# A change to a kernel

A Trainium2 kernel in Tile. Each change is traced through the code before it is run; then its result is given, and at the end why.

## The reference

~~~python
import numpy as np
import jax
import jax.numpy as jnp
def _softmax(x, axis=-1):
    return jax.nn.softmax(x, axis=axis)
def _gelu(x):
    return jax.nn.gelu(x, approximate=True)
def _silu(x):
    return jax.nn.silu(x)
def _sigmoid(x):
    return jax.nn.sigmoid(x)
def _layernorm(x, axis=-1, eps=1e-05):
    m = jnp.mean(x, axis=axis, keepdims=True)
    v = jnp.var(x, axis=axis, keepdims=True)
    return (x - m) / jnp.sqrt(v + eps)
def _scatter_add(tgt, idx, src, axis=0):
    return tgt.at[idx].add(src)
def _segment_sum(src, seg, n):
    return jax.ops.segment_sum(src, seg, n)
kernel_name = 'mk_gnn_resnorm_d1_gnn_r8_2c994b'
def setup_inputs(seed: int=0):
    np.random.seed(seed)
    _w = jnp.asarray
    def _rec_inputs():
        import jax
        import jax.numpy as jnp
        _gk = jax.random.key(seed)
        x = -0.0005121 + 1.001 * jax.random.normal(jax.random.fold_in(_gk, 1), (6250, 64), jnp.float32)
        _s = jax.random.randint(jax.random.fold_in(_gk, 2), (100000,), 0, 6250, jnp.int32)
        _d = jax.random.randint(jax.random.fold_in(_gk, 3), (100000,), 0, 6250, jnp.int32)
        _loop = jnp.arange(6250, dtype=jnp.int32)
        src = jnp.concatenate([_s, _d, _loop])
        dst = jnp.concatenate([_d, _s, _loop])
        _o = jnp.argsort(dst, stable=True)
        src = src[_o]
        dst = dst[_o]
        edge_attr_64 = 0.000189758 + 1.00013 * jax.random.normal(jax.random.fold_in(_gk, 12), (206250, 64), jnp.float32)
        return (x, src, dst, edge_attr_64)
    x, src, dst, edge_attr_64 = _rec_inputs()
    def _L0_gnn_setup():
        import jax, jax.numpy as jnp
        import numpy as np
        N_NODES = 6250
        N_EDGES = 100000
        IN_NODE = 64
        IN_EDGE = 64
        HIDDEN = 128
        OUT_NODE = 64
        def _linear_params(key, fan_in, fan_out):
            k1, k2 = jax.random.split(key)
            bound = 1.0 / np.sqrt(fan_in)
            W = jax.random.uniform(k1, (fan_out, fan_in), jnp.float32, -bound, bound)
            b = jax.random.uniform(k2, (fan_out,), jnp.float32, -bound, bound)
            return (W, b)
        key = jax.random.key(seed)
        ks = jax.random.split(key, 10)
        src_node_features = jax.random.normal(ks[0], (N_NODES, IN_NODE), jnp.float32)
        edge_index = jax.random.randint(ks[1], (2, N_EDGES), 0, N_NODES, dtype=jnp.int32).astype(jnp.int64)
        edge_attr = jax.random.normal(ks[2], (N_EDGES, IN_EDGE), jnp.float32)
        u = jax.random.normal(ks[3], (1, 16), jnp.float32)
        batch = jnp.zeros((N_NODES,), jnp.int64)
        W1a, b1a = _linear_params(ks[4], IN_NODE + IN_EDGE, HIDDEN)
        W1b, b1b = _linear_params(ks[5], HIDDEN, OUT_NODE)
        W2a, b2a = _linear_params(ks[6], IN_NODE + OUT_NODE, HIDDEN)
        W2b, b2b = _linear_params(ks[7], HIDDEN, OUT_NODE)
        Wr, br = _linear_params(ks[8], OUT_NODE + IN_NODE, OUT_NODE)
        return {'src_node_features': src_node_features, 'edge_index': edge_index, 'edge_attr': edge_attr, 'u': u, 'batch': batch, 'W1a': W1a, 'b1a': b1a, 'W1b': W1b, 'b1b': b1b, 'W2a': W2a, 'b2a': b2a, 'W2b': W2b, 'b2b': b2b, 'Wr': Wr, 'br': br}
    _L0_gnn_all = _L0_gnn_setup()
    _L0_gnn_in = {k: v for k, v in _L0_gnn_all.items() if k in ('u', 'W1a', 'b1a', 'W1b', 'b1b', 'W2a', 'b2a', 'W2b', 'b2b', 'Wr', 'br')}
    del _L0_gnn_all
    return {'x': x, 'src': src, 'dst': dst, 'edge_attr_64': edge_attr_64, 'L0_gnn_u': _L0_gnn_in['u'], 'L0_gnn_W1a': _L0_gnn_in['W1a'], 'L0_gnn_b1a': _L0_gnn_in['b1a'], 'L0_gnn_W1b': _L0_gnn_in['W1b'], 'L0_gnn_b1b': _L0_gnn_in['b1b'], 'L0_gnn_W2a': _L0_gnn_in['W2a'], 'L0_gnn_b2a': _L0_gnn_in['b2a'], 'L0_gnn_W2b': _L0_gnn_in['W2b'], 'L0_gnn_b2b': _L0_gnn_in['b2b'], 'L0_gnn_Wr': _L0_gnn_in['Wr'], 'L0_gnn_br': _L0_gnn_in['br']}
def reference(x, src, dst, edge_attr_64, L0_gnn_u, L0_gnn_W1a, L0_gnn_b1a, L0_gnn_W1b, L0_gnn_b1b, L0_gnn_W2a, L0_gnn_b2a, L0_gnn_W2b, L0_gnn_b2b, L0_gnn_Wr, L0_gnn_br):
    import jax
    import jax.numpy as jnp
    def _L0_gnn_ref(src_node_features, edge_index, edge_attr, u, batch, W1a, b1a, W1b, b1b, W2a, b2a, W2b, b2b, Wr, br):
        import jax, jax.numpy as jnp
        import numpy as np
        N_NODES = 6250
        N_EDGES = 100000
        IN_NODE = 64
        IN_EDGE = 64
        HIDDEN = 128
        OUT_NODE = 64
        def _linear_params(key, fan_in, fan_out):
            k1, k2 = jax.random.split(key)
            bound = 1.0 / np.sqrt(fan_in)
            W = jax.random.uniform(k1, (fan_out, fan_in), jnp.float32, -bound, bound)
            b = jax.random.uniform(k2, (fan_out,), jnp.float32, -bound, bound)
            return (W, b)
        n_nodes = src_node_features.shape[0]
        row, col = (edge_index[0], edge_index[1])
        msg = jnp.concatenate([src_node_features[col], edge_attr], axis=1)
        h = jax.nn.relu(msg @ W1a.T + b1a)
        h = h @ W1b.T + b1b
        sums = jax.ops.segment_sum(h, row, num_segments=n_nodes)
        counts = jax.ops.segment_sum(jnp.ones((h.shape[0],), h.dtype), row, num_segments=n_nodes)
        agg = sums / jnp.maximum(counts, 1.0)[:, None]
        z = jnp.concatenate([src_node_features, agg], axis=1)
        z = jax.nn.relu(z @ W2a.T + b2a)
        z = z @ W2b.T + b2b
        out = jnp.concatenate([z, src_node_features], axis=1) @ Wr.T + br
        return out
    edge_index = jnp.stack([src, dst])
    batch0 = jnp.zeros((6250,), jnp.int32)
    x = _layernorm(x + _L0_gnn_ref(x, edge_index, edge_attr_64, L0_gnn_u, batch0, L0_gnn_W1a, L0_gnn_b1a, L0_gnn_W1b, L0_gnn_b1b, L0_gnn_W2a, L0_gnn_b2a, L0_gnn_W2b, L0_gnn_b2b, L0_gnn_Wr, L0_gnn_br), axis=-1)
    return x
_drawn_inputs = setup_inputs
def setup_inputs(seed=0):
    import zlib
    import numpy as np
    out = dict(_drawn_inputs(seed))
    spreads = {}
    factors = {'edge_attr_64': 8.0,
     'L0_gnn_W1a': 8.0,
     'L0_gnn_b1a': 30.821,
     'L0_gnn_W1b': 8.0,
     'L0_gnn_b1b': 58.172,
     'L0_gnn_b2a': 28.271,
     'L0_gnn_b2b': 11.011,
     'L0_gnn_br': 4.291}
    for name, (base, spread) in spreads.items():
        noise = np.random.default_rng([zlib.crc32(name.encode()), seed]).standard_normal(out[name].shape)
        drawn = base * np.exp(spread * noise) if base else spread * noise
        out[name] = jnp.asarray(drawn.astype(out[name].dtype))
    for name, factor in factors.items():
        out[name] = (out[name] * factor).astype(out[name].dtype)
    return out
~~~

## The kernel

This version passes the check below. Parts that the changes do not touch are left out, as marked.

~~~python
from contextlib import ExitStack
import concourse.bass as bass
import concourse.tile as tile
from concourse import mybir
from concourse._compat import with_exitstack
from concourse.masks import make_identity
F32 = mybir.dt.float32
BF16 = mybir.dt.bfloat16
I32 = mybir.dt.int32
U16 = mybir.dt.uint16
AF = mybir.ActivationFunctionType
ALU = mybir.AluOpType
# ... lines 13 to 39 left out
):
# ... lines 41 to 44 left out
    NT = E // P
# ... lines 46 to 69 left out
    before = const.tile([P, P], F32, name="before")
    nc.vector.tensor_scalar(before, diff_i, 0.0, None, op0=ALU.is_gt)
# ... lines 72 to 207 left out
    ):
# ... lines 209 to 232 left out
        def scatter(idx, data):
# ... lines 234 to 239 left out
            tc.declare_no_dep(s.ins, group="slots", reason="each slot is written once")
# ... lines 241 to 311 left out
                    nc.tensor.matmul(ps[:, r, :], oh[:, r, j, :], rt[:, r, j, : D + 1], start=True, stop=True)
                if was is None:
                    nc.vector.tensor_copy(acc[:, :, j, :], ps)
                else:
                    for r in range(RUNS):
                        t = r * RUN + t0 + j
                        nc.vector.scalar_tensor_tensor(
                            acc[:, r, j, :], was[:, r, :], keep[:, t : t + 1], ps[:, r, :],
                            op0=ALU.mult, op1=ALU.add,
                        )
                was = acc[:, :, j, :]
            nc.scalar.dma_start(sums_v[:, :, t0 : t0 + RED, :], acc)
        nc.vector.tensor_copy(ends_at, was)
    with (
        tc.tile_pool(name="node1", bufs=1) as n1,
        tc.tile_pool(name="nw", bufs=3) as nw,
        tc.tile_pool(name="nw_ps", bufs=2, space=PSUM) as nps,
    ):
        for b in range(NB):
            nc.gpsimd.indirect_dma_start(
                out=agg[:, b, :],
                out_offset=None,
                in_=sums,
                in_offset=bass.IndirectOffsetOnAxis(ap=lastidx[:, b : b + 1], axis=0),
            )
        for r in range(RUNS - 1):
            part = n1.tile([P, NB, D + 1], F32, name="part")
            nc.vector.tensor_tensor(
                part,
                ends_at[:, r : r + 1, :].to_broadcast([P, NB, D + 1]),
                cross[:, r, :, None].to_broadcast([P, NB, D + 1]),
                op=ALU.mult,
            )
            nc.vector.tensor_add(agg, agg, part)
        xb = n1.tile([P, NB, D], F32, name="xb")
        nc.vector.tensor_add(xb, zin[:, :, :D], br_t[:, None, :].to_broadcast([P, NB, D]))
        rc = n1.tile([P, NB], F32, name="rc")
        y = n1.tile([P, NB, D], F32, name="y")
        mv = n1.tile([P, NB, 2], F32, name="mv")
        for b0 in range(0, NB, SUB):
            n = min(SUB, NB - b0)
            bs = slice(b0, b0 + n)
            nc.vector.tensor_scalar(rc[:, bs], agg[:, bs, D], 1.0, None, op0=ALU.max)
            nc.vector.reciprocal(rc[:, bs], rc[:, bs])
            nc.vector.tensor_tensor(
                zin[:, bs, D:], agg[:, bs, :D], rc[:, bs, None].to_broadcast([P, n, D]), op=ALU.mult
            )
            tr = nps.tile([P, SUB * P], F32, name="ntr")
            for j in range(n):
                nc.tensor.transpose(tr[:, j * P : (j + 1) * P], zin[:, b0 + j, :], ident)
            zT = nw.tile([P, SUB * P], F32, name="zT")
            nc.vector.tensor_copy(zT[:, : n * P], tr[:, : n * P])
            p1 = nps.tile([P, SUB * P], F32, name="np1")
            nc.tensor.matmul(p1[:, : n * P], w2a_t, zT[:, : n * P], start=True, stop=True)
            z1 = nw.tile([P, SUB * P], F32, name="z1")
            nc.scalar.activation(z1[:, : n * P], p1[:, : n * P], AF.Relu, bias=b2a_t)
            p2 = nps.tile([D, SUB * P], F32, name="np2")
            nc.tensor.matmul(p2[:, : n * P], w2b_t, z1[:, : n * P], start=True, stop=True)
            z2 = nw.tile([D, SUB * P], F32, name="z2")
            nc.scalar.activation(z2[:, : n * P], p2[:, : n * P], AF.Identity, bias=b2b_t)
            p3 = nps.tile([P, SUB, D], F32, name="np3")
            for j in range(n):
                js = slice(j * P, (j + 1) * P)
                nc.tensor.matmul(p3[:, j, :], z2[:, js], wrz_t, start=True, stop=False)
                nc.tensor.matmul(p3[:, j, :], zT[:D, js], wrx_t, start=False, stop=True)
            nc.vector.tensor_add(y[:, bs, :], p3[:, :n, :], xb[:, bs, :])
            st = nw.tile([P, SUB, 6], F32, name="st")
            for j in range(n):
                nc.vector.bn_stats(st[:, j, :], y[:, b0 + j, :])
                nc.vector.bn_aggr(mv[:, b0 + j, :], st[:, j, :])
        rstd = n1.tile([P, NB], F32, name="rstd")
        nc.scalar.activation(rstd, mv[:, :, 1], AF.Sqrt, bias=eps)
        nc.vector.reciprocal(rstd, rstd)
        for b in range(NB):
            nc.vector.tensor_scalar(
                y[:, b, :], y[:, b, :], mv[:, b, 0:1], rstd[:, b : b + 1], op0=ALU.subtract, op1=ALU.mult
            )
        nc.sync.dma_start(out[: NF * P].rearrange("(b p) f -> p b f", p=P), y[:, :NF, :])
        nc.sync.dma_start(out[NF * P :], y[:REM, NF, :])
NG = 13
# ... lines 392 to 398 stand in the diff
BIG = 2.0**20
LATE = 4
BUFS = 3
RD = 6
# ... lines 403 to 409 stand in the diff
REST = 336
AT = (5, 12)
FAR = -1000.0
def order_of(ngr):
    return [i * STEP % ngr for i in range(ngr)]
@with_exitstack
def fast_path(
    ctx: ExitStack,
    tc: tile.TileContext,
    flag: bass.AP,
    xT: bass.AP,
    srcT: bass.AP,
    dst: bass.AP,
    first: bass.AP,
    edgeT: bass.AP,
    w1b: bass.AP,
    w2b: bass.AP,
    w1aT: bass.AP,
    b1a: bass.AP,
    w1bT: bass.AP,
    b1b: bass.AP,
    w2aT: bass.AP,
    b2a: bass.AP,
    w2bT: bass.AP,
    b2b: bass.AP,
    wrT: bass.AP,
    br: bass.AP,
    out: bass.AP,
):
    nc = tc.nc
    D, N = xT.shape
    H = w1aT.shape[1]
    NT = srcT.shape[1]
    E = NT * P
    NB = N // P + 1
    NGR = NT // NG
    REM = N - (NB - 1) * P
    NE = len(EPOCHS)
    W = H + 2
    BLK = NG
    HALF = -(-NB // 2)
    T = BLK + 1
    order = order_of(NGR)
    assert NT % NG == 0 and NGR == sum(EPOCHS) and HEAD % BLK == 0 and sorted(order) == list(range(NGR))
    class Epoch:
        pass
    class Step:
        def __init__(self, epoch, at, lo, hi):
            self.epoch, self.at, self.lo, self.hi = epoch, at, lo, hi
    def by_bin(of_bin, of_rest):
        return [of_bin] * (NB - 1) + [of_rest]
    def edges_of(b, n):
        nodes = min(N, (b + 1) * P) - b * P
        mean = n * BLK * P * nodes * (1 / N - 1 / E)
        return nodes, mean, SPREAD * mean**0.5
    def low_of(b, n):
        _, mean, dev = edges_of(b, n)
        return max(0, int(mean - dev)) // P
    epochs, at_blk = [], 0
    for e, n in enumerate(EPOCHS):
        ep_ = Epoch()
        ep_.first, ep_.end = at_blk, at_blk + n
        at_blk += n
        taken = order[ep_.first : ep_.end]
        def top_of(b):
            nodes, mean, dev = edges_of(b, n)
            own = [
                min((g + 1) * N / NGR, b * P + nodes) - max(g * N / NGR, b * P)
                for g in taken
            ]
            own = sum(v for v in own if v > 0)
            rest = E % N if b == NB - 1 and NGR - 1 in taken else 0
            return -(-int(mean + own + rest + dev + 2 * SPREAD) // P)
        ep_.cap = by_bin(max(top_of(b) for b in range(NB - 1)), top_of(NB - 1))
        ep_.low = by_bin(low_of(0, n), low_of(NB - 1, n))
        ep_.steps, lo = [], by_bin(0, 0)
        for t in FULL if e == 0 else ():
            at = next(k for k in range(n) if low_of(0, k) >= t)
            hi_ = by_bin(t, low_of(NB - 1, at))
            ep_.steps.append(Step(ep_, at, lo, hi_))
            lo = hi_
        assert all(a <= b for a, b in zip(lo, ep_.low))
        ep_.steps.append(Step(ep_, ep_.end, lo, ep_.cap))
        epochs.append(ep_)
    steps = [st for ep_ in epochs for st in ep_.steps]
    PADT = max(c - l for ep_ in epochs[:BUFS] for c, l in zip(ep_.cap, ep_.low))
    STRIDE = max(epochs[0].cap) * P
    for e, ep_ in enumerate(epochs[BUFS:]):
        assert all(a >= b for a, b in zip(epochs[e % BUFS].cap, ep_.cap))
    const = ctx.enter_context(tc.tile_pool(name="fconst", bufs=1))
    dram = ctx.enter_context(tc.tile_pool(name="fdram", bufs=1, space=DRAM))
    buffers = [dram.tile([NB * STRIDE, W], F32, name=f"rows{i}") for i in range(BUFS)]
    for e, ep_ in enumerate(epochs):
        ep_.rows = buffers[e % BUFS]
    relt = dram.tile([NGR, NG * P], BF16, name="relt")
    ytab = dram.tile([NB * P, H], F32, name="ytab")
    by_edge = ctx.enter_context(ExitStack())
    ep = by_edge.enter_context(tc.tile_pool(name="fedge", bufs=1))
    base_i = const.tile([1, NGR], I32, name="base_i")
    nc.sync.dma_start(base_i, first.rearrange("(o g) -> o g", o=1))
    rt_all = ep.tile([P, READS, RD * W], F32, name="rt")
    rts = [rt_all[:, i, :].rearrange("p (t f) -> p t f", f=W) for i in range(READS)]
    def lent(i, n):
        return rt_all.rearrange("p i f -> p (i f)")[:, i : i + n]
    src_i = lent(0, NT).bitcast(I32)
    nc.sync.dma_start(src_i[:, :HEAD], srcT[:, :HEAD])
    near_i = const.tile([P, NEAR], I32, name="near_i")
    nc.sync.dma_start(near_i[D:, :], first[:NEAR].rearrange("(o g) -> o g", o=1).to_broadcast([WIN, NEAR]))
    def load(ap, name):
        t = const.tile(list(ap.shape), F32, name=name)
        nc.sync.dma_start(t, ap)
        return t
    def column(ap, name):
        t = const.tile([ap.shape[0], 1], F32, name=name)
        nc.sync.dma_start(t, ap.rearrange("(p o) -> p o", o=1))
        return t
# ... lines 526 to 532 stand in the diff
    zT = const.tile([P, NB * P], F32, name="zT")
    near = lent(2 * NT + NG * P * 3 // 2, NEAR * WIN).rearrange("p (g w) -> p g w", w=WIN)
    nc.vector.memset(zT[:D, N:], 0.0)
    iota_i = const.tile([P, P], I32, name="iota_i")
    nc.gpsimd.iota(iota_i, pattern=[[1, P]], base=0, channel_multiplier=0)
    diff_i = const.tile([P, P], I32, name="diff_i")
    nc.gpsimd.iota(diff_i, pattern=[[1, P]], base=0, channel_multiplier=-1)
    eye_b = const.tile([P, P], F32, name="eye_b")
    nc.vector.tensor_scalar(eye_b, diff_i, 0.0, BIG, op0=ALU.is_equal, op1=ALU.mult)
    ones = const.tile([P, P], F32, name="ones")
    nc.vector.memset(ones, 1.0)
    part_i = const.tile([P, 1], I32, name="part_i")
    nc.gpsimd.iota(part_i, pattern=[[0, 1]], base=0, channel_multiplier=1)
    part_f = const.tile([P, 1], F32, name="part_f")
    nc.vector.tensor_copy(part_f, part_i)
    nc.gpsimd.memset(near[: D + 1], 1.0)
    for e, ep_ in enumerate(epochs):
        ep_.tot = const.tile([P, 2 * HALF], F32, name=f"tot{e}")
    win_i = const.tile([1, NGR], I32, name="win_i")
    nc.vector.tensor_scalar(win_i, base_i, float(N - WIN), None, op0=ALU.min)
    hi = ep.tile([P, NT], BF16, name="hi")
    lo = ep.tile([P, NT], BF16, name="lo")
    rowidx = ep.tile([P, NT], I32, name="rowidx")
    def bins(c0, c1):
        tmp_i = lent(NT, NT)[:, c0:c1].bitcast(I32)
        nc.vector.tensor_scalar(tmp_i, src_i[:, c0:c1], 7, None, op0=ALU.arith_shift_right)
        nc.vector.tensor_copy(hi[:, c0:c1], tmp_i)
        nc.vector.tensor_scalar(tmp_i, src_i[:, c0:c1], P - 1, None, op0=ALU.bitwise_and)
        nc.scalar.copy(lo[:, c0:c1], tmp_i)
    ident = const.tile([P, P], F32, name="ident")
    make_identity(nc, ident)
    padrow = const.tile([P, PADT * W], F32, name="padrow")
    nc.gpsimd.memset(padrow, 0.0)
    eps = const.tile([P, 1], F32, name="eps")
    nc.gpsimd.memset(eps, EPS)
    part = const.tile([P, NB, H + 1], F32, name="part")
    with (
        tc.tile_pool(name="orow", bufs=1) as op,
        tc.tile_pool(name="oh", bufs=3) as ohp,
        tc.tile_pool(name="node", bufs=4) as nodep,
        tc.tile_pool(name="cps", bufs=1, space=PSUM) as cpp,
        tc.tile_pool(name="slotp", bufs=1, space=PSUM) as slpp,
        tc.tile_pool(name="sps", bufs=2, space=PSUM) as spp,
        tc.tile_pool(name="hps", bufs=3, space=PSUM) as hp,
    ):
        by_slot = ctx.enter_context(ExitStack())
        rp = by_slot.enter_context(tc.tile_pool(name="rhs", bufs=1))
        slp = by_slot.enter_context(tc.tile_pool(name="slot", bufs=2))
        slp1 = by_slot.enter_context(tc.tile_pool(name="slot1", bufs=1))
        rest = const.tile([P, REST], F32, name="rest")
        orows = [op.tile([P, BLK, W], F32, name=f"orow{i}") for i in range(ROWS)]
        for r in orows:
            nc.gpsimd.memset(r[:, :, H], 1.0)
        rhss = [rp.tile([P, NG * P], F32, name=f"rhs{i}") for i in range(EDGES)]
        def edges(g):
            nc.sync.dma_start(rhss[g % EDGES][:D, :], edgeT[:, g * NG * P : (g + 1) * NG * P])
        dst_i = lent(2 * NT, NG * P)[:NGR].bitcast(I32)
        rel = lent(2 * NT + NG * P, NG * P // 2)[:NGR].bitcast(BF16)
        out_of = const.tile([P, 2], F32, name="out_of")
        nc.vector.memset(out_of, 0.0)
        at_i = const.tile([NGR, 1], I32, name="at_i")
        at_f = const.tile([NGR, 1], F32, name="at_f")
        def load_x():
            half = NB // 2 * P
            nc.sync.dma_start(
                zT[D : D + 1, :].rearrange("o (b p) -> o b p", p=P), ones[:1, None, :].to_broadcast([1, NB, P])
            )
            nc.sync.dma_start(zT[:D, :half], xT[:, :half])
            nc.sync.dma_start(zT[:D, half:N], xT[:, half:])
        def load_dst():
            nc.sync.dma_start(at_i, first.rearrange("(g o) -> g o", o=1))
            nc.sync.dma_start(dst_i, dst.rearrange("(g e) -> g e", e=NG * P))
        def places_in_windows():
            nc.vector.tensor_scalar(at_f, at_i, float(N - WIN), None, op0=ALU.min)
            nc.vector.tensor_scalar(rel, dst_i, at_f, None, op0=ALU.subtract)
            nc.sync.dma_start(relt, rel)
        yv = ytab.rearrange("(b p) h -> p b h", p=P)
        def y_rows(b_lo, b_hi):
            for b0 in range(b_lo, b_hi, SUB):
                n = min(SUB, b_hi - b0)
# ... lines 613 to 639 left out
        near_f = steady[:, P + 2 + HALF * T :][:, :NEAR]
# ... lines 641 to 752 left out
        def group(g):
            rhs = rhss[g % EDGES]
            if g < NEAR:
                all_of = dst[g * NG * P : (g + 1) * NG * P].rearrange("(o e) -> o e", o=1)
                s = nc.sync.dma_start(rhs[D:, :].bitcast(I32), all_of.to_broadcast([WIN, NG * P]))
                edges(g)
                w = nc.sync.value_load(win_i[0:1, g : g + 1], min_val=0, max_val=N - WIN)
                nc.sync.dma_start(near[:D, g, :], xT[:, bass.ds(w, WIN)])
                return rhs, None, mv[g % MV]
            edges(g)
            half = NG * P // 2
            rel = rhs[D:, :].bitcast(BF16).rearrange("p (h e) -> p h e", h=2)[:, :, half:]
            s = nc.sync.dma_start(
                rel, relt[g : g + 1, :].rearrange("o (h e) -> o h e", h=2).to_broadcast([WIN, 2, half])
            )
            w = nc.sync.value_load(win_i[0:1, g : g + 1], min_val=0, max_val=N - WIN)
            m = mv[g % MV]
            nc.sync.dma_start(m[D:, :], ytab[bass.ds(w, WIN), :])
            return rhs, rel, m
        def columns(g):
            rhs, rel, _ = made[g]
            if g < NEAR:
# ... lines 775 to 783 left out
        def window(g):
            ps = hp.tile([P, H], F32, name="h_ps")
            nc.tensor.matmul(ps[D:, :], near[: D + 1, g, :], w1x_t, start=True, stop=True)
            nc.scalar.copy(mv[g % MV][D:, :], ps[D:, :])
        made = {}
        def hidden(k, parts):
            orow = orows[k % ROWS]
            rhs, _, m = made[k]
# ... lines 792 to 797 left out
        def scatter(ep_, k):
            e, orow = epochs.index(ep_), orows[k % ROWS]
            for j in range(BLK):
# ... lines 801 to 807 left out
                tc.declare_no_dep(s.ins, group=f"slots{e}", reason="each slot is written once")
# ... lines 809 to 813 left out
                for i, st in enumerate(ep_.steps[:-1]):
                    if st.at <= k:
                        tc.declare_no_dep(s.ins, group=f"reads{i}", reason="later edges have later slots")
                if k < EARLY:
                    tc.declare_no_dep(s.ins, group="cleared", reason="no edge has these slots yet")
# ... lines 819 to 826 left out
        def clear(e, i):
# ... lines 828 to 831 left out
            for b0, b1 in parts:
# ... lines 833 to 839 left out
                if e == 0:
                    tc.declare_no_dep(s.ins, group="slots0", reason="no edge has these slots yet")
                    tc.add_to_no_dep_group("cleared", s.ins)
                    cleared.append(s.ins)
        def read(k, st, b0, nb, t0, n):
            rt = rts[state["rt"] % READS][:, : nb * n, :]
# ... lines 846 to 850 left out
            if st is not st.epoch.steps[-1]:
                for j in range(st.at, k + 1):
                    tc.declare_no_dep(s.ins, group=f"block{j}", reason="later edges have later slots")
# ... lines 854 to 900 left out
                b += nb
            return res
        def groups_of(st):
            res, bins_, tiles = [], 0, 0
            for b, nb, t0, n in reads_of(st):
                c = nb * (st.hi[b] - st.lo[b])
                if t0 == st.lo[b]:
                    if not res or bins_ + nb > SUMS or tiles + c > TILES:
                        res.append([])
                        bins_, tiles = 0, 0
                    bins_, tiles = bins_ + nb, tiles + c
                res[-1].append((b, nb, t0, n))
            return res
        class Sums:
            def __init__(self, k, st, reads):
                self.st, self.reads = st, [(*r, read(k, st, *r)) for r in reads]
                self.b0 = reads[0][0]
                self.nb = reads[-1][0] + reads[-1][1] - self.b0
        issued, marked, totals = [], [], []
        def mark():
            if issued:
                g = issued.pop(0)
                g.oh = nodes_of(g.st, g.reads)
                marked.append(g)
        def collect(n):
            while len(totals) > n:
                g = totals.pop(0)
                to = part[:, g.b0 : g.b0 + g.nb, :]
                if g.st is steps[0]:
                    nc.scalar.copy(to, g.ps[:, : g.nb, :])
                else:
                    nc.vector.tensor_add(to, to, g.ps[:, : g.nb, :])
        def sum_next():
            if not marked:
                mark()
            g = marked.pop(0)
            g.ps = spp.tile([P, SUMS, H + 1], F32, name="sum_ps")
            summed(g.st, g.reads, g.oh, lambda b: g.ps[:, b - g.b0, :])
            totals.append(g)
            mark()
            collect(1)
            return g
        epoch_of = [ep_ for ep_ in epochs for _ in range(ep_.end - ep_.first)]
        groups_at = [[] for _ in range(NGR + LATE)]
        for st, after in zip(steps, steps[1:]):
            grs = groups_of(st)
            n = after.at - st.at
            for i in range(n):
                groups_at[st.at + LATE + i] = [(st, g) for g in grs[i * len(grs) // n : (i + 1) * len(grs) // n]]
        to_issue = []
        def issue(k):
            while to_issue and sum(len(g.reads) for g in issued + marked) + len(to_issue[0][1]) <= READS:
                issued.append(Sums(k, *to_issue.pop(0)))
        clears = {5 + 2 * i: (0, i) for i in range(CLEAR)}
        for e in range(1, BUFS):
            clears.update({8 * e + 2 + 2 * i: (e, i) for i in range(CLEAR)})
        assert max(clears) < EPOCHS[0] and 5 + 2 * CLEAR <= EARLY
        nq = zT
        xr = const.tile([P, NB, D], F32, name="xr")
        def nodes_ahead(b0):
            n = min(SUB, NB - b0)
            cols = slice(b0 * P, (b0 + n) * P)
            qp = hp.tile([P, SUB * P], F32, name="h_ps")
            nc.tensor.matmul(qp[:, : n * P], w2x_t, zT[: D + 1, cols], start=True, stop=True)
            xp = hp.tile([P, 2, SUB, D], F32, name="h_ps")
            for j in range(n):
                b = slice((b0 + j) * P, (b0 + j + 1) * P)
                nc.tensor.matmul(xp[:, 0, j, :], zT[: D + 1, b], wrx_t, start=True, stop=True)
            nc.vector.tensor_scalar(nq[:, cols], qp[:, : n * P], -1.0, None, op0=ALU.mult)
            nc.scalar.copy(xr[:, b0 : b0 + n, :], xp[:, 0, :n, :])
            for j in range(n):
                b = slice((b0 + j) * P, (b0 + j + 1) * P)
                nc.tensor.matmul(xp[:, 1, j, :], nq[:, b], nwzz_t, start=True, stop=True)
            nc.vector.tensor_add(xr[:, b0 : b0 + n, :], xr[:, b0 : b0 + n, :], xp[:, 1, :n, :])
        in_order = ctx.enter_context(ExitStack())
        in_order.enter_context(
            tc.manual_schedule(
                engines={
                    mybir.EngineType.PE, mybir.EngineType.Activation, mybir.EngineType.DVE, mybir.EngineType.SP,
                    mybir.EngineType.Pool,
# ... lines 981 to 995 stand in the diff
            if k == 0:
                hidden(k, ((0, 4), (4, 3), (7, 3), (10, 3)))
                window(1)
                columns(1)
                ahead = bins_of(1)
            if k + 1 < NGR:
                counts = counts_of(*ahead)
            if k > 0:
# ... lines 1004 to 1018 stand in the diff
            if k == 1:
                wn1b, wn2b = load(w1b, "wn1b"), load(w2b, "wn2b")
                b1b_c, b2b_c = column(b1b, "b1b_c"), column(b2b, "b2b_c")
                w2x_t = const.tile([D + 1, H], F32, name="w2x_t")
                nc.sync.dma_start(w2x_t[:D, :], w2aT[:D])
                nc.sync.dma_start(w2x_t[D:, :], b2a.rearrange("(o p) -> o p", o=1))
                w2m_t = load(w2aT[D:], "w2m_t")
                wrz_t = load(wrT[:D], "wrz_t")
                wrx_t = const.tile([D + 1, D], F32, name="wrx_t")
                nc.sync.dma_start(wrx_t[:D, :], wrT[D:])
                nc.sync.dma_start(wrx_t[D:, :], br.rearrange("(o p) -> o p", o=1))
            if k == 4:
                wps = hp.tile([P, P], F32, name="h_ps")
                nc.tensor.matmul(wps, wn1b, w2m_t, start=True, stop=True)
                wam_t = const.tile([P, P], F32, name="wam_t")
                nc.vector.tensor_copy(wam_t, wps)
                wps = hp.tile([P, D], F32, name="h_ps")
                nc.tensor.matmul(wps, wn2b, wrz_t, start=True, stop=True)
                wzz_t = const.tile([P, D], F32, name="wzz_t")
                nc.vector.tensor_copy(wzz_t, wps)
                nwzz_t = const.tile([P, D], F32, name="nwzz_t")
                nc.vector.tensor_scalar(nwzz_t, wps, -1.0, None, op0=ALU.mult)
                wps = hp.tile([P, H + D], F32, name="h_ps")
                nc.tensor.matmul(wps[D : D + 1, :H], b1b_c, w2m_t, start=True, stop=True)
                nc.tensor.matmul(wps[D : D + 1, H:], b2b_c, wrz_t, start=True, stop=True)
                nc.vector.tensor_add(w2x_t[D:, :], w2x_t[D:, :], wps[D : D + 1, :H])
                nc.vector.tensor_add(wrx_t[D:, :], wrx_t[D:, :], wps[D : D + 1, H:])
                nc.vector.tensor_add(wrx_t[:D, :], wrx_t[:D, :], ident[:D, :D])
            if 0 <= k - PRE < -(-NB // SUB):
                nodes_ahead((k - PRE) * SUB)
# ... lines 1049 to 1054 stand in the diff
                    issue(k)
                if i == 0 and k + 1 < NGR:
                    slots(k + 1, counts)
                if i == min(1, max(due, 1) - 1):
                    if k > 0:
                        hidden(k, ((10, 3),))
                    made.pop(k)
# ... lines 1062 to 1070 stand in the diff
            to_issue += groups_at[k]
            issue(k)
            while issued or marked:
                sum_next()
                issue(k)
        last = steps[-1]
        NF = N // P
        by_slot.close()
        with tc.tile_pool(name="nw", bufs=3) as nw:
            class Nodes:
                def __init__(self, g):
                    self.b0, self.nb = g.b0, g.nb
                    self.bins = slice(g.b0, g.b0 + g.nb)
                    self.cols = slice(g.b0 * P, (g.b0 + g.nb) * P)
                def means(self):
                    rc = nw.tile([P, SUMS], F32, name="rc")[:, : self.nb]
                    nc.vector.tensor_scalar(rc, part[:, self.bins, H], 1.0, None, op0=ALU.max)
                    nc.vector.reciprocal(rc, rc)
                    self.agg = nw.tile([P, SUMS, H], F32, name="agg")
                    for j in range(self.nb):
                        nc.scalar.activation(
                            self.agg[:, j, :], part[:, self.b0 + j, :H], AF.Copy, scale=rc[:, j : j + 1]
                        )
                def turned(self):
                    tr = hp.tile([P, SUMS * P], F32, name="h_ps")
                    for j in range(self.nb):
                        nc.tensor.transpose(tr[:, j * P : (j + 1) * P], self.agg[:, j, :], ident)
                    self.aT = nw.tile([P, SUMS * P], F32, name="aT")[:, : self.nb * P]
                    nc.scalar.copy(self.aT, tr[:, : self.nb * P])
                def layer(self):
                    p1 = hp.tile([P, SUMS * P], F32, name="h_ps")[:, : self.nb * P]
                    nc.tensor.matmul(p1, wam_t, self.aT, start=True, stop=True)
                    nc.vector.tensor_max(nq[:, self.cols], nq[:, self.cols], p1)
                def residual(self):
                    p3 = hp.tile([P, SUMS, D], F32, name="h_ps")
                    for j in range(self.nb):
                        b = slice((self.b0 + j) * P, (self.b0 + j + 1) * P)
                        nc.tensor.matmul(p3[:, j, :], nq[:, b], wzz_t, start=True, stop=True)
                    y = self.y = nw.tile([P, SUMS, D], F32, name="y")
                    nc.vector.tensor_add(y[:, : self.nb, :], p3[:, : self.nb, :], xr[:, self.bins, :])
                    st = nw.tile([P, SUMS, 6], F32, name="st")
                    self.mvr = nw.tile([P, SUMS, 2], F32, name="mvr")
                    for j in range(self.nb):
                        nc.vector.bn_stats(st[:, j, :], y[:, j, :])
                    for j in range(self.nb):
                        nc.vector.bn_aggr(self.mvr[:, j, :], st[:, j, :])
                def written(self):
                    n, y, mvr, b0 = self.nb, self.y, self.mvr, self.b0
                    rstd = nw.tile([P, SUMS], F32, name="rstd")
                    nc.scalar.activation(rstd[:, :n], mvr[:, :n, 1], AF.Sqrt, bias=eps)
                    nc.vector.reciprocal(rstd[:, :n], rstd[:, :n])
                    off = nw.tile([P, SUMS], F32, name="off")
                    nc.vector.scalar_tensor_tensor(
                        off[:, :n], mvr[:, :n, 0], -1.0, rstd[:, :n], op0=ALU.mult, op1=ALU.mult
                    )
                    for j in range(n):
                        nc.scalar.activation(
                            y[:, j, :], y[:, j, :], AF.Identity, bias=off[:, j : j + 1], scale=rstd[:, j : j + 1]
                        )
                    full = min(n, NF - b0)
                    if full > 0:
                        nc.sync.dma_start(
                            out[b0 * P : (b0 + full) * P].rearrange("(b p) f -> p b f", p=P), y[:, :full, :]
                        )
                    if full < n:
                        nc.sync.dma_start(out[NF * P :], y[:REM, full, :])
            to_issue += [(last, g) for g in groups_of(last)]
            n_last, on_way = len(to_issue), []
            for i in range(n_last + 5):
                issue(NGR)
                if i < n_last:
                    on_way.append(Nodes(sum_next()))
                else:
                    collect(0)
                issue(NGR)
                for lag, stage in enumerate(("means", "turned", "layer", "residual", "written"), 1):
                    if 0 <= i - lag < n_last:
                        getattr(on_way[i - lag], stage)()
            in_order.close()
            nc.vector.tensor_scalar(bad[:, 0:1], out_of[:, 0:1], 0.0, None, op0=ALU.is_lt)
            nc.vector.tensor_scalar(bad[:, 1:2], out_of[:, 1:2], float(WIN - 1), None, op0=ALU.is_gt)
            for ep_ in epochs:
                wrong(ep_.tot, ep_.cap, ALU.is_gt, nw)
                wrong(ep_.tot, ep_.low, ALU.is_lt, nw)
            past = nw.tile([P, 1], F32, name="past")
            nc.vector.tensor_scalar(past, part_f, float(REM), None, op0=ALU.is_ge)
            cnt_all = nw.tile([P, NB], F32, name="cnt_all")
            nc.vector.tensor_copy(cnt_all, part[:, :, H])
            nc.vector.tensor_add(cnt_all[:, NB - 1 :], cnt_all[:, NB - 1 :], past)
            none = nw.tile([P, NB], F32, name="none")
            nc.vector.tensor_scalar(
                none, cnt_all, 0.5, None, op0=ALU.is_lt, op1=ALU.add, accum_out=bad[:, 2:3]
            )
            assert state["bad"] <= NBAD
            bad_ps = slpp.tile([P, NBAD], F32, name="cnt_ps")
            nc.tensor.matmul(bad_ps, ones, bad, start=True, stop=True)
            sum_bad = nw.tile([P, 1], F32, name="sum_bad")
            nc.vector.tensor_reduce(sum_bad, bad_ps, axis=mybir.AxisListType.X, op=ALU.add)
            nc.vector.tensor_scalar(flag, sum_bad, 1.0e6, None, op0=ALU.min)
    by_edge.close()
_WEIGHTS = ["W1a", "b1a", "W1b", "b1b", "W2a", "b2a", "W2b", "b2b", "Wr", "br"]
def kernel(**inputs):
    import numpy as np
    import concourse.bacc as bacc
    from concourse.bass_utils import run_bass_kernel_spmd
    x, src, dst, edge = (np.asarray(inputs[k]) for k in ("x", "src", "dst", "edge_attr_64"))
    n, e = x.shape[0], src.shape[0]
    rest = -e % (P * GRP)
    src = np.pad(src, (0, rest), constant_values=n)
    dst = np.pad(dst, (0, rest), constant_values=n - 1)
    edge = np.pad(edge, ((0, rest), (0, 0)))
    of = (np.asarray(order_of(src.size // (P * NG)))[:, None] * (P * NG) + np.arange(P * NG)).reshape(-1)
    src_o, dst_o, edge_o = src[of], dst[of], edge[of]
    arrays = {
        "x": x,
        "src": src,
        "dst": dst,
        "edge": edge,
        "xT": x.T,
        "srcT": src_o.reshape(-1, P).T,
        "dst_o": dst_o,
        "first": dst_o[:: P * NG],
        "edgeT": edge_o.T,
    }
    for k in ("W1b", "W2b"):
        arrays[k.lower()] = np.asarray(inputs["L0_gnn_" + k])
# ... lines 1197 to 1203 stand in the diff
    }
    ap = {k[3:]: v for k, v in ap.items()}
    out = nc.dram_tensor("out_dram", x.shape, F32, kind="ExternalOutput").ap()
    weights = [ap[k] for k in _WEIGHTS]
    with tile.TileContext(nc) as tc:
        with tc.tile_pool(name="flag", bufs=1) as fp:
            flag = fp.tile([P, 1], I32, name="flag")
            fast_path(
                tc, flag, *[ap[k] for k in ("xT", "srcT", "dst_o", "first", "edgeT", "w1b", "w2b")], *weights, out
            )
            odd = nc.values_load(flag[0:1, 0:1], min_val=0, max_val=1000000)
            with tc.If(odd > 0):
                general_path(tc, *[ap[k] for k in ("x", "src", "dst", "edge")], *weights, out)
    return run_bass_kernel_spmd(nc, [arrays], core_ids=[0]).results[0]["out_dram"]
~~~

## The check

Each version is built for the chip and then run in the instruction-level simulator with its race detector on. The run must end, and the outputs must be finite and agree with the reference within bounds. A version can fail by a data race, a semaphore race, a deadlock, NaN or inf, wrong values, a read of memory that it has not written, or a refusal by the build. The simulator fills memory that was never written with NaN and refuses most reads of bytes that still belong to an earlier tile. Tile gives a tile its slot at its first write; tiles of one tag take their slots in the order in which the code first writes them, while other ready work may be reordered; a deadlock over slots is found when the kernel is built.

## Change 1, to the kernel above

~~~diff
--- before.py
+++ after.py
@@ -392,7 +392,7 @@
 WIN = 64
 STEP = 77
 EPOCHS = (82, 17, 14, 7, 4)
-NEAR = 8
+NEAR = 9
 Y_AHEAD = 32
 HEAD = 117
 FULL = (4, 8, 12, 16, 18)
@@ -403,7 +403,7 @@
 SUMS, TILES = 3, 14
 SEG = 9
 PRE = 6
-ROWS, EDGES, READS = 5, 4, 9
+ROWS, EDGES, READS = 5, 5, 9
 SPREAD = 4.8
 EARLY = 14
 CLEAR = 4
@@ -526,7 +526,7 @@
     w1x_t = const.tile([D + 1, H], F32, name="w1x_t")
     nc.scalar.dma_start(w1x_t[:D, :], w1aT[:D])
     nc.scalar.dma_start(w1x_t[D:, :], b1a.rearrange("(o p) -> o p", o=1))
-    MV = 4
+    MV = EDGES
     mvs = const.tile([P, MV, H], F32, name="mv")
     nc.scalar.dma_start(mvs[:D], w1aT[D:, None, :].to_broadcast([D, MV, H]))
     mv = [mvs[:, i, :] for i in range(MV)]
@@ -981,15 +981,13 @@
                 }
             )
         )
-        for g in range(3):
+        for g in range(EDGES - 1):
             made[g] = group(g)
         window(0)
         counts = counts_of(*bins_of(0))
         columns(0)
         slots(0, counts)
         for k, ep_ in enumerate(epoch_of):
-            if k + 3 < NGR:
-                made[k + 3] = group(k + 3)
             due = len(issued) + len(marked) + len(to_issue)
             to_issue += groups_at[k]
             nc.scalar.copy(orows[k % ROWS][:, :, H + 1], lo[:, k * BLK : (k + 1) * BLK])
@@ -1004,15 +1002,15 @@
                 hidden(k, ((0, 4), (4, 3), (7, 3)))
             if k + 2 < NEAR:
                 window(k + 2)
-            if k == NEAR - 6:
+            if k == NEAR - EDGES - 2:
                 load_x()
                 load_dst()
             if k + 2 < NGR:
                 columns(k + 2)
                 ahead = bins_of(k + 2)
-            if k == NEAR - 5:
+            if k == NEAR - EDGES - 1:
                 nc.sync.dma_start(src_i[:, HEAD:], srcT[:, HEAD:])
-            if k == NEAR - 2:
+            if k == NEAR - EDGES + 2:
                 bins(HEAD, NT)
                 for i, o in enumerate((ALU.min, ALU.max)):
                     nc.vector.tensor_reduce(out_of[:NGR, i : i + 1], rel, axis=mybir.AxisListType.X, op=o)
@@ -1049,6 +1047,8 @@
             if k in clears:
                 clear(*clears[k])
             issue(k)
+            if k + EDGES - 1 < NGR:
+                made[k + EDGES - 1] = group(k + EDGES - 1)
             for i in range(max(due, 1)):
                 if due > 0:
                     sum_next()
@@ -1062,9 +1062,9 @@
                     scatter(ep_, k)
             if due == 0:
                 collect(0)
-            if k == NEAR - 5:
+            if k == NEAR - EDGES - 1:
                 y_rows(0, Y_AHEAD)
-            if k == NEAR - 4:
+            if k == NEAR - EDGES:
                 y_rows(Y_AHEAD, NB)
                 places_in_windows()
         for k in range(NGR, NGR + LATE):
@@ -1197,7 +1197,7 @@
     for k in _WEIGHTS:
         arrays[k] = np.asarray(inputs["L0_gnn_" + k]).T
     arrays = {f"in_{k}": np.ascontiguousarray(a) for k, a in arrays.items()}
-    nc = bacc.Bacc("TRN2", target_bir_lowering=False, num_devices=1)
+    nc = bacc.Bacc("TRN2", target_bir_lowering=False, num_devices=1, dynamic_dma_scratch_size=8192)
     ap = {
         k: nc.dram_tensor(k, a.shape, mybir.dt.from_np(a.dtype), kind="ExternalInput").ap()
         for k, a in arrays.items()
~~~

### Trace

1. The diff in order.
 - `NEAR` 8→9: sizes `near_i`, `near`, `near_f` and the blocks that take raw `dst` and an `xT` window.
 - `EDGES` 4→5: one more `rhs` tile.
 - `MV` 4→`EDGES`: one more slot in `mvs`.
 - Prologue `range(3)`→`range(4)`, and `group(k + 3)` leaves the top of the loop.
 - The triggers for `load_x`/`load_dst`, the tail of `src_i` and `bins` are reworded with `EDGES`.
 - `group(k + 4)` now follows `issue(k)`.
 - The `y_rows` and `places_in_windows` triggers are reworded.
 - `dynamic_dma_scratch_size=8192` is added.

2. Trigger values. `NEAR - EDGES - 2` = 2 (was 8-6 = 2). `NEAR - EDGES - 1` = 3 (was 3), twice. `NEAR - EDGES + 2` = 6 (was 6). `NEAR - EDGES` = 4 (was 4). Every event stays on its trip.

3. Is the first table-reading group issued after the tables? `group(g)` takes `relt` and `ytab` from g = 9. `made[k + EDGES - 1]` gives 9 at k = 5. `y_rows(0, Y_AHEAD)` is in trip 3; `y_rows(Y_AHEAD, NB)` and `places_in_windows()` end trip 4. The writers precede the reader in code, so Tile sees a RAW on both DRAM tiles. `group(8)` at k = 4 sits before those calls but takes the `g < NEAR` branch and reads neither `relt` nor `ytab`. Had `NEAR` stayed 8 with the writes still in trips 3 and 4, it would have read an unwritten table; 9 closes that.

4. Who fills `made` before `columns`? Before the loop it holds 0..3. k = 0: `columns(1)`, `columns(2)`, then group(4) is added. k = 1: `columns(3)` uses made[3], then group(5). At k = 60: `columns(62)`, with 63 present, then group(64). NGR = 82+17+14+7+4 = 124; k = 119 makes 123, k = 120 makes none, and `columns(123)` at k = 121 finds it. `made.pop(k)` follows the last `hidden(k)`. All keys exist.

5. Reuse of `rhs`. `group(k + 4)` writes slot (k+4)%5 = (k-1)%5. Its last reader is `hidden(k-1, ((10, 3),))` in trip k-1, earlier in code. k = 1 writes slot 0 (block 0); k = 5 writes slot 4 (block 4); k = 119 writes slot 3 (block 118, 118%5 = 3). Blocks k..k+3 hold the other four slots. The WAR is tracked, and the SP wait points only to earlier PE work.

6. Reuse of `mv`. It has the same modulus, so the same residents. `window(k+2)` writes `mv[(k+2)%5][D:]`: k = 6 gives window(8) in slot 3, whose old user is block 3. `group(9)` at k = 5 puts `ytab` rows in slot 4, after block 4. Would the new slot 4 lack edge weights? `mvs[:D]` is loaded by one DMA broadcast to `[D, MV, H]`, and MV is 5 there, so slot 4 is filled too. The source may repeat by the Trainium skill's DMA rules.

7. Windows for block 8. `near[:D, 8, :]` is written by group(8) at k = 4; row D gets ones from `memset(near[: D + 1], 1.0)`, whose AP includes the ninth block. `window(8)` runs at k = 6 since 8 < 9. `near_i` loads `first[:NEAR]`, nine columns. The window start is at most N-64, so the xT slice stays inside 6250.

8. Does the enlarged `near` leave its lent memory? rt_all has 9·6·130 = 7020 words. NT = 124·13 = 1612. Offset is 3224 + 2496 = 5720; the end is 5720 + 576 = 6296, inside. `rel` ends at 3224 + 1664 + 832 = 5720, touching but not overlapping. The old end was 6232, below slot 8's start at 6240; the new one reaches into slot 8. Is that slot read into before window(8)? The first step needs low_of(0,k) ≥ 4: the mean is about 33.05k; k = 19 gives 628-120 = 508 < 512, k = 20 gives 661-123 = 538. Reads therefore begin from trip 24, against window(8) in trip 6, and all views belong to one tracked tile. It closes.

9. `near_f = steady[:, P + 2 + HALF * T :][:, :NEAR]`: NB = 49, HALF = 25, T = 14, so it starts at 480 and now ends at 489. If `steady` is one 512-word bank it fits; its declaration is left out. The printed slice itself grows with `NEAR`.

10. Bins. `HEAD` = 117 is nine blocks, 0..8. `bins_of(8)` is at k = 6, before `bins(HEAD, NT)` later in that trip; `bins_of(9)` is at k = 7. `src_i[:, HEAD:]` is loaded in trip 3. The reduction over `rel` in trip 6 follows its write in trip 4.

11. In-place `nq = zT` starts at k = PRE = 6; the last `y_rows` read is in trip 4. `window` uses `near`, not `zT`, so the later window(8) is not touched by `nodes_ahead`.

12. The moved `group` on the SP queue. It now stands behind `clear` and `issue(k)`. The loads of `issue(k)` may wait for scatters of blocks before k; scatter(k) comes after. Scatter k needs rhs k, which was loaded four trips earlier. Every wait points backwards in code under the manual order, so no cycle forms. The `declare_no_dep` groups are keyed on k, `st.at` and `EARLY`; scatter, clear and read keep their relative order, and `group` touches none of `rows`. Each `value_load` result is used directly by the next DMA, so register lifetimes do not lengthen.

13. Space. Growth per partition: rhs 1664·4 = 6656, mvs 128·4 = 512, near_i 4 (at most 32 with padding), at most 7200 bytes. The scratch goes from 16 KiB to 8 KiB, releasing 8192. The net is smaller by about 992 bytes, so a layout that fitted still fits.

14. Is 8 KiB of descriptor scratch enough? The Trainium skill's hang page warns that too many descriptors for the carveout on the Pool queue can hang. The printed gather of the general path takes one index per partition, 128 rows, about eight data pairs per engine at 16 bytes each: small. The scatter's DMA lines are left out, but they are unchanged. Nothing printed shows a large Pool DMA. Residual doubt stays here.

15. Weighing. The timing constants land on the same trips, the modulo buffers have one dead slot when refilled, and the space is paid for. The riskiest new access is group(9)'s read of `relt` and `ytab` at k = 5, closed by `if k == NEAR - EDGES:` placing the final writes in trip 4. The forecast is a pass, with the smaller scratch and the unseen `steady` as the remaining risks.

Verdict before the run: it passes the check (chance of passing: 83 in 100).

### Result

The version passed the check. It also gave the right result on a Trainium2 chip.

## Why change 1 passed

A near version produced NaN or inf:

~~~text
NonfiniteError: relt_67 has 106496 nan elements, 100%
~~~

From that version to this one:

~~~diff
--- before.py
+++ after.py
@@ -393,5 +393,5 @@
 STEP = 77
 EPOCHS = (82, 17, 14, 7, 4)
-NEAR = 8
+NEAR = 9
 Y_AHEAD = 32
 HEAD = 117
@@ -1003,5 +1003,5 @@
             if k + 2 < NEAR:
                 window(k + 2)
-            if k == NEAR - 6:
+            if k == NEAR - EDGES - 2:
                 load_x()
                 load_dst()
@@ -1009,7 +1009,7 @@
                 columns(k + 2)
                 ahead = bins_of(k + 2)
-            if k == NEAR - 5:
+            if k == NEAR - EDGES - 1:
                 nc.sync.dma_start(src_i[:, HEAD:], srcT[:, HEAD:])
-            if k == NEAR - 2:
+            if k == NEAR - EDGES + 2:
                 bins(HEAD, NT)
                 for i, o in enumerate((ALU.min, ALU.max)):
@@ -1063,7 +1063,7 @@
             if due == 0:
                 collect(0)
-            if k == NEAR - 5:
+            if k == NEAR - EDGES - 1:
                 y_rows(0, Y_AHEAD)
-            if k == NEAR - 4:
+            if k == NEAR - EDGES:
                 y_rows(Y_AHEAD, NB)
                 places_in_windows()
~~~

The place most easily broken is the first group that reads the tables. For `g >= NEAR`, `group(g)` loads `relt[g : g + 1, :]` and `ytab[bass.ds(w, WIN), :]`. `relt` is written only by `places_in_windows()`, at the end of trip 4. `ytab` is filled in trips 3 and 4.

The prefetch now runs as `made[k + EDGES - 1] = group(k + EDGES - 1)` with `EDGES` = 5, so trip 4 issues group(8) before those calls. With `NEAR = 9`, group(8) takes the branch that reads `dst` and `xT`. The first table read is group(9) in trip 5, after the writes. In the earlier kernel `group(k + 3)` issued group(8) in trip 5, so `NEAR = 8` was enough.

The near version kept `NEAR = 8`. Its triggers `NEAR - 5` and `NEAR - 4` still gave trips 3 and 4, so group(8) read `relt` ahead of its writer. A dependency orders a read only behind writes already made in program order, so nothing held it back. The message fits: 106496 = 64 × 1664, which is `WIN` copies of one row of `NG * P` places, all NaN. The simulator fills unwritten memory with NaN. The rewritten triggers keep the events on the same trips while `NEAR` rises.

The trace in hindsight. The forecast was right. Step 3 decided it: group(9) at k = 5 follows the writes of trip 4, and it names the failure that `NEAR` = 8 would give with the writes still in trips 3 and 4, which the near run shows. The recount agrees: 124 groups; slot (k+4)%5 is the slot of block k-1; `near` ends at word 6296 of 7020; growth of at most 7200 bytes against 8192 released.

Step 9 rested on the left-out declaration of `steady`, and step 14 on left-out scatter lines. The simulator pass and the right result on the chip settle both for these inputs: the layout fits and the 8192-byte scratch did not hang.

To carry over. When a prefetch is moved or deepened, work out the trip that issues the first consumer of a table built inside the loop, and check that it comes after the table's last write in program order, within the same trip too.
